# A change to a kernel

A Trainium2 kernel in Tile. Each change is traced through the code before it is run; then its result is given, and at the end why.

## The inputs

From the reference program:

~~~python
kernel_name = 'mk_gnn_preln_d1_gnn_r8_e49cb8'
_drawn_inputs = setup_inputs
def setup_inputs(seed: int=0):
    np.random.seed(seed)
    _w = jnp.asarray
    def _rec_inputs():
        import jax
        import jax.numpy as jnp
        _gk = jax.random.key(seed)
        x = -0.0003713 + 1 * jax.random.normal(jax.random.fold_in(_gk, 1), (6250, 256), jnp.float32)
        src = jax.random.randint(jax.random.fold_in(_gk, 2), (100000,), 0, 6250, jnp.int32)
        dst = jax.random.randint(jax.random.fold_in(_gk, 3), (100000,), 0, 6250, jnp.int32)
        _o = jnp.argsort(dst, stable=True)
        src = src[_o]
        dst = dst[_o]
        return (x, src, dst)
    x, src, dst = _rec_inputs()
    def _L0_gnn_setup():
        import jax, jax.numpy as jnp
        import numpy as np
        N = 6250
        E = 100000
        C = 256
        NOUT = 64
        NL = 4
        def _glorot(key, shape):
            fan_in, fan_out = (shape[-2], shape[-1])
            lim = np.sqrt(6.0 / (fan_in + fan_out)).astype(np.float32)
            return jax.random.uniform(key, shape, jnp.float32, -lim, lim)
        key = jax.random.key(seed)
        ks = jax.random.split(key, 16)
        inp = {'x': jax.random.normal(ks[0], (N, C), jnp.float32), 'src': jax.random.randint(ks[1], (E,), 0, N, jnp.int32), 'dst': jax.random.randint(ks[2], (E,), 0, N, jnp.int32), 'W1s': _glorot(ks[3], (NL - 1, C, C)), 'b1s': jax.random.normal(ks[4], (NL - 1, C), jnp.float32) * 0.01, 'W2s': _glorot(ks[5], (NL - 1, C, C)), 'b2s': jax.random.normal(ks[6], (NL - 1, C), jnp.float32) * 0.01, 'W3s': _glorot(ks[7], (NL - 1, C, C)), 'b3s': jax.random.normal(ks[8], (NL - 1, C), jnp.float32) * 0.01, 'cW1': _glorot(ks[9], (C, C)), 'cb1': jax.random.normal(ks[10], (C,), jnp.float32) * 0.01, 'cW2': _glorot(ks[11], (C, NOUT)), 'cb2': jax.random.normal(ks[12], (NOUT,), jnp.float32) * 0.01, 'cW3': _glorot(ks[13], (NOUT, C)), 'cb3': jax.random.normal(ks[14], (C,), jnp.float32) * 0.01}
        return inp
    _L0_gnn_all = _L0_gnn_setup()
    _L0_gnn_in = {k: v for k, v in _L0_gnn_all.items() if k in ('W1s', 'b1s', 'W2s', 'b2s', 'W3s', 'b3s', 'cW1', 'cb1', 'cW2', 'cb2', 'cW3', 'cb3')}
    del _L0_gnn_all
    return {'x': x, 'src': src, 'dst': dst, 'L0_gnn_W1s': _L0_gnn_in['W1s'], 'L0_gnn_b1s': _L0_gnn_in['b1s'], 'L0_gnn_W2s': _L0_gnn_in['W2s'], 'L0_gnn_b2s': _L0_gnn_in['b2s'], 'L0_gnn_W3s': _L0_gnn_in['W3s'], 'L0_gnn_b3s': _L0_gnn_in['b3s'], 'L0_gnn_cW1': _L0_gnn_in['cW1'], 'L0_gnn_cb1': _L0_gnn_in['cb1'], 'L0_gnn_cW2': _L0_gnn_in['cW2'], 'L0_gnn_cb2': _L0_gnn_in['cb2'], 'L0_gnn_cW3': _L0_gnn_in['cW3'], 'L0_gnn_cb3': _L0_gnn_in['cb3']}
def setup_inputs(seed=0):
    import zlib
    import numpy as np
    out = dict(_drawn_inputs(seed))
    spreads = {}
    factors = {'x': 36.531,
     'L0_gnn_b1s': 64.0,
     'L0_gnn_b2s': 39.015,
     'L0_gnn_b3s': 29.823,
     'L0_gnn_cb1': 200.0,
     'L0_gnn_cb2': 200.0,
     'L0_gnn_cb3': 200.0}
    for name, (base, spread) in spreads.items():
        noise = np.random.default_rng([zlib.crc32(name.encode()), seed]).standard_normal(out[name].shape)
        drawn = base * np.exp(spread * noise) if base else spread * noise
        out[name] = jnp.asarray(drawn.astype(out[name].dtype))
    for name, factor in factors.items():
        out[name] = (out[name] * factor).astype(out[name].dtype)
    return out
~~~

## The kernel

This version passes the check below. Parts that the changes do not touch are left out, as marked.

~~~python
from contextlib import ExitStack
import concourse.bass as bass
import concourse.tile as tile
from concourse import mybir
from concourse.masks import make_identity
from concourse._compat import with_exitstack
F32 = mybir.dt.float32
I32 = mybir.dt.int32
U8 = mybir.dt.uint8
F32R = mybir.dt.float32r
BF16 = mybir.dt.bfloat16
AF = mybir.ActivationFunctionType
OP = mybir.AluOpType
PSUM = bass.MemoryType.PSUM
DRAM = bass.MemoryType.DRAM
P = 128
@with_exitstack
def any_edges(
    ctx: ExitStack,
# ... lines 20 to 33 left out
    cW3: bass.AP,
    cb3: bass.AP,
    out: bass.AP,
):
    nc = tc.nc
    N, C = x.shape
    (E,) = src.shape
    NLAYER = W1s.shape[0]
    NOUT = cW2.shape[1]
    EPS = 1e-5
    KC = C // P
    NT = -(-N // P)
    LAST = N - (NT - 1) * P
# ... lines 47 to 51 left out
    AHEAD = 8
    GN = 4
    groups = [(t, min(GN, NT - t)) for t in range(0, NT, GN)]
    const = ctx.enter_context(tc.tile_pool(name="const", bufs=1))
    dram = ctx.enter_context(tc.tile_pool(name="dram", bufs=1, space=DRAM))
# ... lines 57 to 69 left out
    slots = dram.tile([P * NSLOT, 1], I32, name="slots")
    tables = [dram.tile([N + 1, C], F32, name=f"table{l}") for l in range(NLAYER + 1)]
    for tb in tables:
        nc.scalar.dma_start(out=tb[N:N + 1, :], in_=zrow)
    def rows_io(ap, t0, n, sb, load):
        whole = n if t0 + n < NT or LAST == P else n - 1
        if whole:
            d = ap[t0 * P:(t0 + whole) * P, :].rearrange("(t p) c -> p t c", p=P)
            s = sb[:, :whole, :]
            nc.sync.dma_start(out=s if load else d, in_=d if load else s)
        if whole < n:
            d = ap[(t0 + whole) * P:N, :]
            s = sb[:LAST, whole, :]
            nc.sync.dma_start(out=s if load else d, in_=d if load else s)
    def load_x(pool, t0, n):
        xt = pool.tile([P, GN, C], F32, name="xt", bufs=3)
        if t0 + n == NT and LAST < P:
            nc.vector.memset(xt[:, n - 1, :], 0.0)
        rows_io(x, t0, n, xt, True)
        return xt
    acc3 = acc.rearrange("p (t c) -> p t c", c=C)
    def norm_relu(pool):
        for t0, n in groups:
            xt = load_x(pool, t0, n)
            for i in range(n):
                stats = pool.tile([P, nc.vector.BN_STATS_DIM], F32, name="stats")
                nc.vector.bn_stats(stats, xt[:, i, :])
# ... lines 97 to 103 left out
                nc.vector.tensor_scalar(h, xt[:, i, :], mv[:, 0:1], rstd[:, 0:1],
                                        op0=OP.subtract, op1=OP.mult)
                nc.scalar.activation(acc3[:, t0 + i, :], h, AF.Relu)
            rows_io(tables[0], t0, n, acc3[:, t0:t0 + n, :], False)
    with tc.tile_pool(name="prep", bufs=1) as prep, tc.tile_pool(
        name="norm", bufs=2
    ) as norm, tc.tile_pool(
        name="prep_ps", bufs=2, space=PSUM
    ) as pps, tc.tile_pool(name="prep_ps1", bufs=1, space=PSUM) as pps1:
        fill = prep.tile([P, NSLOT], I32, name="fill")
        nc.vector.memset(fill, N * P)
# ... lines 115 to 121 left out
        nc.vector.memset(src_i, N)
# ... lines 123 to 146 left out
        before = prep.tile([P, P], F32, name="before")
        nc.vector.tensor_scalar(before, before_i, 0.0, None, op0=OP.is_gt)
# ... lines 149 to 153 left out
        for b in range(NB):
            nc.vector.tensor_scalar(eq[:, b, :], hi, float(b), None, op0=OP.is_equal,
                                    op1=OP.add, accum_out=cnt[:, b:b + 1])
# ... lines 157 to 159 left out
        nc.vector.tensor_scalar(tiles_i, tot, float(P - 1), None, op0=OP.add)
        nc.vector.tensor_scalar(tiles_i, tiles_i, 7, None, op0=OP.arith_shift_right)
        tiles = prep.tile([P, NB], F32, name="tiles")
        nc.vector.tensor_copy(tiles, tiles_i)
        ends = prep.tile([P, NB], F32, name="ends")
        nc.vector.tensor_tensor_scan(ends, ones_row[:, :NB], tiles, 0.0, op0=OP.mult, op1=OP.add)
        base = prep.tile([P, NB], F32, name="base")
        nc.vector.tensor_sub(base, ends, tiles)
        nc.vector.tensor_scalar(base, base, float(P), -1.0, op0=OP.mult, op1=OP.add)
        prior = pps1.tile([P, NB], F32, name="prior")
        nc.tensor.matmul(prior, before, cnt, start=True, stop=True)
# ... lines 171 to 174 left out
        nc.vector.tensor_scalar(tt_i[:NB], tot_t[:NB], float(P - 1), None, op0=OP.add)
# ... lines 176 to 184 left out
        for s in range(0, NSLOT, 512):
            w = min(512, NSLOT - s)
            row = pps1.tile([1, 512], F32, name="row")
            nc.tensor.matmul(row[:, :w], ones[:NT, :1], begun[:NT, s:s + w], start=True, stop=True)
            nc.vector.tensor_scalar(off[:, s:s + w], row[:, :w], -1.0, float(C),
                                    op0=OP.add, op1=OP.mult)
        rank = prep.tile([P, EC], F32, name="rank")
        nc.vector.memset(rank, 0.0)
        for b in range(NB):
            run = pps.tile([P, EC], F32, name="run")
            nc.vector.tensor_tensor_scan(run, ones_row, eq[:, b, :], base[:, b:b + 1],
                                         op0=OP.mult, op1=OP.add)
            nc.vector.copy_predicated(rank, eq[:, b, :], run)
        slot = prep.tile([P, EC], I32, name="slot")
# ... lines 199 to 201 left out
        nc.vector.tensor_scalar(slot, slot, 7, None, op0=OP.arith_shift_right)
        addr = prep.tile([P, EC], I32, name="addr")
        nc.vector.scalar_tensor_tensor(addr, lane, float(NSLOT), slot, op0=OP.mult, op1=OP.add)
        scatters = []
        for c in range(EC):
            st = nc.gpsimd.indirect_dma_start(
                out=slots[:, :],
                out_offset=bass.IndirectOffsetOnAxis(ap=addr[:, c:c + 1], axis=0),
# ... lines 210 to 212 left out
            tc.declare_no_dep(st.ins, group="scatter", reason="each edge has a slot of its own")
            tc.add_to_no_dep_group("scatter", st.ins)
            scatters.append(st.ins)
        norm_relu(norm)
        held = prep.tile([P, NSLOT], I32, name="held")
# ... lines 218 to 224 left out
        nc.vector.tensor_scalar(idx, held, 7, None, op0=OP.arith_shift_right)
# ... lines 226 to 228 left out
    wpool = ctx.enter_context(tc.tile_pool(name="weights", bufs=1))
# ... lines 230 to 247 left out
    for l in range(NLAYER):
        layers.append((
# ... lines 250 to 253 left out
    cw3 = wpool.tile([NOUT, C], F32, name="cw3")
    nc.scalar.dma_start(out=cw3, in_=cW3)
    head = (load_w("cw1", cW1), load_b("cb1", cb1), load_w("cw2", cW2), load_b("cb2", cb2),
            cw3, load_bcast("cb3", cb3))
    work = ctx.enter_context(tc.tile_pool(name="work", bufs=2))
    gath = ctx.enter_context(tc.tile_pool(name="gath", bufs=24))
    hots = ctx.enter_context(tc.tile_pool(name="hots", bufs=AHEAD + 4))
    ps_e = ctx.enter_context(tc.tile_pool(name="ps_e", bufs=3, space=PSUM))
    ps_m = ctx.enter_context(tc.tile_pool(name="ps_m", bufs=5, space=PSUM))
    def aggregate(table):
        rows, hot, at = {}, {}, {}
        def ready(j):
            rows[j] = gath.tile([P, C], F32, name="rows")
            nc.gpsimd.indirect_dma_start(
                out=rows[j], out_offset=None, in_=table[:, :],
                in_offset=bass.IndirectOffsetOnAxis(ap=idx[:, j:j + 1], axis=0),
            )
            hot[j] = hots.tile([P, P], F32, name="hot")
            nc.vector.tensor_scalar(hot[j], iota_lo, lo[:, j:j + 1], None, op0=OP.is_equal)
        with tc.manual_schedule(engines={mybir.EngineType.DVE}):
            for j in range(AHEAD):
                ready(j)
            for j in range(NTILE):
# ... lines 277 to 281 left out
                if j + AHEAD < NTILE:
                    ready(j + AHEAD)
                sums = ps_e.tile([P, C], F32, name="sums")
                nc.tensor.matmul(sums, hot.pop(j), rows.pop(j), start=True, stop=True)
                dest = acc[:, bass.ds(at[j % GR], C)]
                nc.vector.tensor_tensor(dest, dest, sums, OP.add)
    def dense(hin, k, w, b, m, width, name):
        mc = -(-m // P)
        mp = min(m, P)
        ht = work.tile([P, KC, GN * P], F32, name=name)
# ... lines 292 to 298 left out
    def mlp(weights, mid, table):
        w1, b1, w2, b2, w3, b3 = weights
        for t0, n in groups:
            width = n * P
            ht = work.tile([P, KC, GN * P], F32, name="ht")
# ... lines 304 to 311 left out
            if table is None:
                xt = load_x(work, t0, n)
                nc.gpsimd.tensor_tensor(xt[:, :n, :], xt[:, :n, :],
                                        b3[:, None, :].to_broadcast([P, n, C]), OP.add)
                o = work.tile([P, GN, C], F32, name="o")
            for i in range(0, n, 2):
                m = min(2, n - i)
                ps = ps_m.tile([P, 2, C], F32, name="ps")
                for q in range(m):
                    cols = slice((i + q) * P, (i + q + 1) * P)
                    if table is None:
                        nc.tensor.matmul(ps[:, q, :], h2[:mid, 0, cols], w3, start=True, stop=True)
                    else:
                        for c in range(KC):
                            nc.tensor.matmul(ps[:, q, :], h2[:, c, cols], w3[:, c, :],
                                             start=(c == 0), stop=(c == KC - 1))
                if table is None:
                    nc.vector.tensor_tensor(o[:, i:i + m, :], ps[:, :m, :], xt[:, i:i + m, :], OP.add)
                else:
                    nc.vector.tensor_tensor(acc3[:, t0 + i:t0 + i + m, :], ps[:, :m, :],
                                            b3[:, None, :].to_broadcast([P, m, C]), OP.add)
            if table is None:
                rows_io(out, t0, n, o, False)
            else:
                rows_io(table, t0, n, acc3[:, t0:t0 + n, :], False)
    for l in range(NLAYER):
        aggregate(tables[l])
        mlp(layers[l], C, tables[l + 1])
    aggregate(tables[NLAYER])
    mlp(head, NOUT, None)
@with_exitstack
def sorted_edges(
    ctx: ExitStack,
# ... lines 345 to 359 left out
    cW3: bass.AP,
    cb3: bass.AP,
    out: bass.AP,
):
    nc = tc.nc
    N, C = x.shape
    (E,) = src.shape
    NLAYER = W1s.shape[0]
    NOUT = cW2.shape[1]
    EPS = 1e-5
    KC = C // P
    NT = -(-N // P)
    LAST = N - (NT - 1) * P
# ... lines 373 to 376 left out
    W = 512
    AHEAD = 3
    BATCH = 4
    Q = P // 4
    TS = 9
    T = 2 * TS
    CUT = (3, 5)
    ROUNDS = [(3, 3), (4, 4), (0, 5), (1, 6), (2, 7), (None, 8)]
# ... lines 385 to 392 left out
    assert gone[-2] == panels[-1] and sorted(
        b + i for b, n in gone[:-2] + gone[-1:] + panels for i in range(n)) == list(range(NT))
    NQ = len(gone)
    PW = 4 * T
    left = [T * sum(n for _, n in gone[:q]) for q in range(NQ + 1)]
    const = ctx.enter_context(tc.tile_pool(name="const", bufs=1))
    dram = ctx.enter_context(tc.tile_pool(name="dram", bufs=1, space=DRAM))
    ps_g = ctx.enter_context(tc.tile_pool(name="ps_g", bufs=1, space=PSUM))
    ps_m = ctx.enter_context(tc.tile_pool(name="ps_m", bufs=2, space=PSUM))
    XY = const.tile([P, NT, 2 * C], F32R, name="XY")
    ident = const.tile([P, P], F32, name="ident")
    clT = const.tile([P, 2, GSUB, NSUB - S0], BF16, name="clT")
    cT, loT = clT[:, 0], clT[:, 1]
    idx = const.tile([P, left[NQ]], I32, name="idx")
    rel = const.tile([P, left[NQ]], F32, name="rel")
    colf = const.tile([P, P], F32, name="colf")
    cols = const.tile([P, HW], BF16, name="cols")
# ... lines 410 to 415 stand in the diff
        whole = n if t0 + n < NT or LAST == P else n - 1
        if whole:
            d = ap[t0 * P:(t0 + whole) * P, :].rearrange("(t p) c -> p t c", p=P)
            s = sb[:, :whole, :]
            nc.sync.dma_start(out=s if load else d, in_=d if load else s)
        if whole < n:
            for r0, r1 in ((0, LAST // 16 * 16), (LAST // 16 * 16, LAST)):
                d = ap[(t0 + whole) * P + r0:(t0 + whole) * P + r1, :]
                s = sb[r0:r1, whole, :]
                nc.sync.dma_start(out=s if load else d, in_=d if load else s)
    def load_w(name, ap, pool, queue, **kw):
        k = ap.shape[0] // P
        w = pool.tile([P, k, ap.shape[1]], F32, name=name, **kw)
        queue.dma_start(out=w, in_=ap.rearrange("(k p) n -> p k n", p=P))
        return w
    def load_biases(pool):
        R = 3 * NLAYER + 2
        rows = pool.tile([R, C], F32, name="brows", bufs=1)
        nc.gpsimd.memset(rows, 0.0)
        r = 0
        for ap in (b1s, cb1, b2s, b3s, cb2):
            n, c = ap.shape if len(ap.shape) == 2 else (1, ap.shape[0])
            nc.scalar.dma_start(out=rows[r:r + n, :c], in_=ap if len(ap.shape) == 2
# ... lines 439 to 441 left out
        def turn():
            ps = ps_m.tile([P, W], F32, name="ps")
            for k in range(KC):
                nc.tensor.transpose(ps[:, k * R:(k + 1) * R], rows[:, k * P:(k + 1) * P],
                                    ident[:R, :R])
            nc.scalar.copy(bias, ps[:, :KC * R].rearrange("p (k r) -> p k r", k=KC))
        n = NLAYER + 1
        return turn, ([bias[:, :, l] for l in range(n)],
                      [bias[:, :, n + l] for l in range(NLAYER)] + [bias[:, :, R - 1]],
                      [bias[:, :, n + NLAYER + l] for l in range(NLAYER)])
    def fused(pool, w3_aps, w1_aps):
        loaded = []
        def load(l):
            if l < NLAYER:
                loaded.append((load_w("w3", w3_aps[l], pool, nc.scalar, bufs=2),
# ... lines 457 to 459 left out
        yield
        for l in range(NLAYER):
            w3, w1 = loaded[l]
            w3t = pool.tile([P, KC, C], F32, name="w3t", bufs=1)
            for k in range(KC):
                ps = ps_m.tile([P, W], F32, name="ps")
                for i in range(KC):
                    nc.tensor.transpose(ps[:, i * P:(i + 1) * P], w3[:, i, k * P:(k + 1) * P],
                                        ident)
                nc.scalar.copy(w3t[:, k, :], ps[:, :C])
            b3b = pool.tile([P, KC, P], F32, name="b3b", bufs=1)
            nc.gpsimd.tensor_copy(b3b, b3[l][:, :, None].to_broadcast([P, KC, P]))
            yield
            w = pool.tile([P, KC + 1, C], F32, name="w31", bufs=1)
            for i in range(KC + 1):
                ps = ps_m.tile([P, W], F32, name="ps")
                for k in range(KC):
                    left = w3t[:, k, i * P:(i + 1) * P] if i < KC else b3b[:, k, :]
                    nc.tensor.matmul(ps[:, :C], left, w1[:, k, :], start=(k == 0),
                                     stop=(k == KC - 1))
                nc.scalar.copy(w[:, i, :], ps[:, :C])
            nc.sync.dma_start(out=w31d[l], in_=w.rearrange("p k c -> p (k c)"))
            load(l + 2)
            yield
    split_e = dram.tile([E + P, 2], F32, name="split_e")
    def look(pool):
# ... lines 486 to 502 left out
        yield
# ... lines 504 to 511 left out
        nc.gpsimd.tensor_scalar(edge, edge, 0.5, None, op0=OP.add)
# ... lines 513 to 516 left out
        for h in range(2):
# ... lines 518 to 521 left out
            nc.vector.tensor_scalar(junk[:NSUB, e0:e1], ps[:NSUB, :e1 - e0], low[:NSUB, 0:1], None,
                                    op0=OP.is_lt, op1=OP.add, accum_out=half[:NSUB, h:h + 1])
        at = pool.tile([P, 1], F32, name="at_f", bufs=1)
        nc.vector.tensor_tensor(at[:NSUB], half[:NSUB, 0:1], half[:NSUB, 1:2], OP.add)
        nc.vector.tensor_scalar(at[:NSUB], at[:NSUB], -1.0, float(P), op0=OP.add, op1=OP.mult)
# ... lines 527 to 537 left out
        nc.vector.scalar_tensor_tensor(two[:U, :, 0], low4[:U], 1.0, hi4[:U],
                                       op0=OP.add, op1=OP.add)
        nc.scalar.copy(two[:U, :, 1], lane[:U])
# ... lines 541 to 546 left out
        nc.gpsimd.indirect_dma_start(
            out=near_i[:NSUB, :], out_offset=None, in_=dst.rearrange("(o e) -> o e", o=1),
# ... lines 549 to 554 left out
        yield
# ... lines 556 to 561 left out
        yield
        near = pool.tile([P, NEAR], F32, name="near", bufs=1)
        nc.vector.tensor_scalar(near[:NSUB], near_i[:NSUB], low[:NSUB, 0:1], None, op0=OP.subtract)
# ... lines 565 to 569 left out
        def windows(q0, q1):
            nc.vector.tensor_scalar(starts[:, q0:q1], less[:NSUB, q0:q1], at[:NSUB, 0:1], 2.0,
                                    op0=OP.add, op1=OP.mult)
            for q in range(q0, q1):
                nc.gpsimd.indirect_dma_start(
                    out=wds[:NSUB, q, :, :].rearrange("p e t -> p (e t)"), out_offset=None,
# ... lines 576 to 579 left out
        for q0, q1, a0, a1 in ((0, 4, 11, 13), (4, 8, 13, 15), (8, 11, 15, 17)):
# ... lines 581 to 583 left out
            for q in range(q0, q1):
                nc.vector.tensor_scalar(junk[:NSUB], near[:NSUB], float(GD * q), None,
                                        op0=OP.is_lt, op1=OP.add, accum_out=less[:NSUB, q:q + 1])
            if q1 < DV:
                windows(q0, q1)
                yield
        nc.vector.tensor_scalar(less[:NSUB, DV:], less[:NSUB, DV:], -0.5, float(NEAR // 2),
                                op0=OP.mult, op1=OP.add)
        windows(8, GSUB)
        first = pool.tile([P, GSUB + 1], F32, name="first", bufs=1)
        nc.vector.tensor_scalar(first[:NSUB], less[:NSUB], at[:NSUB, 0:1], None, op0=OP.add)
        size = pool.tile([P, GSUB], F32, name="size", bufs=1)
        nc.vector.tensor_tensor(size[:NSUB], less[:NSUB, 1:], less[:NSUB, :GSUB], OP.subtract)
        yield
        both = pool.tile([P, 2], F32, name="both", bufs=1)
        sel = pool.tile([P, NQ, PW], F32, name="near_i", bufs=1)
        some = pool.tile([P, NQ, PW], F32, name="rel", bufs=1)
# ... lines 601 to 612 left out
        nc.vector.scalar_tensor_tensor(part[:PW], spread[:PW, :, 1], float(-T), spread[:PW, :, 0],
                                       op0=OP.mult, op1=OP.add)
        for q, (b, _) in enumerate(gone):
            nc.vector.tensor_scalar(part[:PW, q:q + 1], part[:PW, q:q + 1], place[:PW, 0:1],
                                    float(T * P * b), op0=OP.add, op1=OP.add)
# ... lines 618 to 621 left out
        nc.vector.tensor_tensor(skip[:PW], part[:PW], skip[:PW], OP.subtract)
        base = pool.tile([P, NQ], F32, name="base", bufs=1)
        nc.vector.tensor_scalar(base[:PW], spread[:PW, :, 1], -1.0, None, op0=OP.add)
        gds = pool.tile([P, 2, NQ, P], I32, name="near_i", bufs=1)
        gd, gs = gds[:, 0], gds[:, 1]
        for q, (_, n) in enumerate(gone):
            for w, e in ((gd, dst), (gs, src)):
                nc.gpsimd.indirect_dma_start(
                    out=w[:n * T, q, :], out_offset=None, in_=e.rearrange("(o e) -> o e", o=1),
                    in_offset=bass.IndirectOffsetOnAxis(ap=from_i[:n * T, q:q + 1], axis=1),
                )
        yield
        H = GSUB // 4
        for q0 in range(0, GSUB, H):
# ... lines 636 to 640 left out
            for t, o in ((r, cT), (wds[:, q0:q0 + H, :, 1], loT)):
# ... lines 642 to 645 left out
                nc.scalar.copy(o[:, q0:q0 + H, :],
                               ps[:, :H * NSUB].rearrange("p (q s) -> p q s", q=H)[:, :, S0:])
            yield
        fd = pool.tile([P, NQ, P], F32, name="wds", bufs=1)
        fs = pool.tile([P, NQ, P], F32, name="near", bufs=1)
        for q, (_, n) in enumerate(gone):
            nc.vector.tensor_scalar(fd[:n * T, q, :], gd[:n * T, q, :], base[:n * T, q:q + 1], None,
                                    op0=OP.subtract)
            nc.vector.scalar_tensor_tensor(fd[:n * T, q, :], colf[:n * T], skip[:n * T, q:q + 1],
                                           fd[:n * T, q, :], op0=OP.is_ge, op1=OP.mult)
            nc.scalar.copy(fs[:n * T, q, :], gs[:n * T, q, :])
        for t, o in ((fd, rel), (fs, idx)):
            ps = ps_m.tile([P, W], F32, name="ps")
            for q, (_, n) in enumerate(gone):
                nc.tensor.transpose(ps[:, left[q]:left[q + 1]], t[:n * T, q, :],
                                    ident[:n * T, :n * T])
            if o is rel:
                nc.vector.tensor_scalar(o, ps[:, :left[NQ]], -1.0, None, op0=OP.add)
            else:
                nc.vector.tensor_copy(o, ps[:, :left[NQ]])
        yield
# ... lines 667 to 673 left out
        nc.vector.tensor_scalar(size[:NSUB, 0:1], less[:NSUB, GSUB:], less[:NSUB, 0:1],
                                float(TS * P), op0=OP.subtract, op1=OP.is_gt)
        nc.vector.tensor_scalar(size[:NSUB, 1:2], less[:NSUB, Q // GD:Q // GD + 1],
                                less[:NSUB, 0:1], float(CUT[1] * P), op0=OP.subtract, op1=OP.is_gt)
        nc.vector.tensor_scalar(size[:NSUB, 2:3], less[:NSUB, Q // GD:Q // GD + 1],
                                less[:NSUB, 0:1], float(CUT[0] * P), op0=OP.subtract, op1=OP.is_lt)
# ... lines 680 to 684 left out
        nc.vector.tensor_reduce(total, bad[:1, :4], axis=mybir.AxisListType.X, op=OP.add)
        nc.vector.tensor_scalar(good, total, 0.0, None, op0=OP.is_equal)
        yield
    def normed(pool, ps_t, ps_z):
# ... lines 689 to 695 left out
        def load(t0):
# ... lines 697 to 700 left out
            rows_io(x, t0, n, xs[t0], True)
# ... lines 702 to 721 left out
        def turn(s):
            n = pairs[s][1]
            hs = h.pop(s)
# ... lines 725 to 730 left out
            nc.scalar.copy(ht[s][:, :, :n * P],
                           pt.rearrange("p (c n) -> p c n", c=KC)[:, :, :n * P])
        def times(s):
            n = pairs[s][1]
            t = ht.pop(s)
# ... lines 736 to 740 left out
        def high(s):
            i0, n = pairs[s]
            v = zp[s][:, :n * C].rearrange("p (i c) -> p i c", c=C)
            nc.scalar.copy(XY[:, i0:i0 + n, :C], v)
            zs[s] = pool.tile([P, 2, C], F32, name="zs", bufs=3)
            nc.scalar.copy(zs[s][:, :n, :], v)
        def low(s):
            i0, n = pairs[s]
            nc.vector.tensor_tensor(XY[:, i0:i0 + n, C:],
                                    zp.pop(s)[:, :n * C].rearrange("p (i c) -> p i c", c=C),
                                    XY[:, i0:i0 + n, :C].bitcast(F32), OP.subtract)
        def keep(s):
            i0, n = pairs[s]
            rows_io(tables[0], i0, n, zs.pop(s), False)
        for t0 in range(0, 4 * G, G):
            load(t0)
        yield
        for s in range(G):
            moments(s)
        yield
        for s in range(len(pairs) + 5):
            for lag, f in ((3, high), (0, scale), (1, turn), (2, times), (-G, moments), (3, low),
                           (5, keep)):
                if 0 <= s - lag < len(pairs) and (f is not moments or s - lag >= G):
# ... lines 765 to 767 left out
            yield
    with tc.manual_schedule():
        with tc.tile_pool(name="prep", bufs=2) as prep, tc.tile_pool(
            name="ps_t", bufs=2, space=PSUM
        ) as ps_t, tc.tile_pool(name="ps_z", bufs=2, space=PSUM) as ps_z:
            looked = look(prep)
            next(looked)
            rows = normed(prep, ps_t, ps_z)
            next(rows)
# ... lines 777 to 779 left out
            ahead_w = fused(prep, [W3s[l] for l in range(NLAYER)],
                            [W1s[l + 1] for l in range(NLAYER - 1)] + [cW1])
            next(ahead_w)
            next(looked)
# ... lines 784 to 786 left out
            next(looked)
            next(rows)
            turn_biases()
            for _ in ahead_w:
                pass
            for i, _ in enumerate(rows):
                if i < 3 or i % 2 == 0:
                    next(looked, None)
            for _ in looked:
                pass
        work = ctx.enter_context(tc.tile_pool(name="work", bufs=1))
        mat = {}
        weights = {}
        def load_weights(l):
            w2 = load_w("w2", W2s[l] if l < NLAYER else cW2, work, nc.sync)
            if l < NLAYER:
# ... lines 803 to 811 stand in the diff
            weights[l] = w2, w3
        batches = [(p, s, q0) for p, (b0, n) in enumerate(panels)
                   for s in range(2 * b0, 2 * (b0 + n)) for q0 in range(0, GSUB, BATCH)]
        hot = {}
        pairs = {}
        def pair(hots, k):
            if k < len(batches):
                s = batches[k][1]
                pairs[s] = hots.tile([P, 2, GSUB, 2], BF16, name="pairs", bufs=3)
                nc.scalar.copy(pairs[s], clT[:, :, :, s - S0, None].to_broadcast([P, 2, GSUB, 2]))
        def one_hot(o, values, which, n):
            shape = [P, BATCH, n // 2, 2]
            nc.vector.tensor_tensor(
                o.rearrange("p q (n t) -> p q n t", t=2),
                values.rearrange("p (n t) -> p n t", t=2)[:, None, :, :].to_broadcast(shape),
                which[:, :, None, :].to_broadcast(shape), OP.is_equal)
        def low_hot(hots, k):
            if k < len(batches):
                p, s, q0 = batches[k]
                lo = hots.tile([P, BATCH, P], BF16, name="lo", bufs=2)
                one_hot(lo, lanes, pairs[s][:, 1, q0:q0 + BATCH, :], P)
                hot[k] = [lo]
        def high_hot(hots, k):
            if k < len(batches):
                p, s, q0 = batches[k]
                hi = hots.tile([P, BATCH, HW], BF16, name="hi", bufs=2)
                one_hot(hi, cols, pairs[s][:, 0, q0:q0 + BATCH, :], HW)
                hot[k].append(hi)
        def build(hots, ats, ps_b):
            each = GSUB // BATCH
            pair(hots, 0)
            low_hot(hots, 0)
            high_hot(hots, 0)
            step = 0
            for k, (p, s, q0) in enumerate(batches):
                i, half = divmod(s - 2 * panels[p][0], 2)
                if half == 0 and q0 == 0:
                    at = ats.tile([P, NT, P], U8, name="at", bufs=2)
                lo, hi = hot.pop(k)
                if q0 == 0:
                    pair(hots, k + each)
                for q in range(0, BATCH, 2):
                    if q == 0:
                        low_hot(hots, k + 1)
                    elif q == 2:
                        high_hot(hots, k + 1)
# ... lines 858 to 865 left out
                    if step % 4:
                        nc.scalar.copy(o, v)
                    else:
                        nc.vector.tensor_copy(o, v)
                    if half and q0 + q + 2 == GSUB:
                        own = at[:, panels[p][0] + i, :]
                        nc.vector.tensor_tensor(own, own, ident, OP.add)
                        nc.sync.dma_start(out=mats[p][:, i, :], in_=at.rearrange("p h d -> p (h d)"))
                    yield
        CH = 7
        def fetch(l, p):
            n = panels[p][1]
            c = len(mat.setdefault((l, p), [])) * P
            at = chunks.tile([P, 4, CH * P], U8, name="at", bufs=4)
            nc.sync.dma_start(out=at[:, :n, :], in_=mats[p][:, :, c:c + CH * P])
            mat[l, p].extend(at[:, :n, j * P:(j + 1) * P] for j in range(CH))
        due, now, free = [], [0], [0]
        def later(n, fn):
            due.append((now[0] + n, fn))
        def tick():
            now[0] += 1
            run = [f for t, f in due if t <= now[0]]
# ... lines 888 to 899 stand in the diff
                bring()
        def bring():
            while wanted and lent[0] < BACK:
                l, j = wanted.pop(0)
                lent[0] += 1
                z = work.tile([P, 1, C], F32, name="back", bufs=BACK)
                if j == NT - 1 and LAST < P:
                    nc.vector.memset(z, 0.0)
                rows_io(tables[l + 1], j, 1, z, True)
                def back(j=j, z=z):
                    split(j, 1, z)
                    later(1, given)
                later(5, back)
        def given():
            lent[0] -= 1
            bring()
        def mlp(l, b0, n, h1, hurry):
            w = n * P
            end = l == NLAYER
            mid = NOUT if end else C
            mp = min(mid, P)
            start = max(now[0] + 2 - hurry, free[0])
            free[0] = start + (5 + (n + 1) // 2 if hurry else 8)
            h2 = []
            def second(i):
                if i == 0:
                    h2.append(work.tile([P, KC, W], F32, name="h2"))
                ps = ps_m.tile([P, W], F32, name="ps")
                for c in range(KC):
                    nc.tensor.matmul(ps[:mp, :w], weights[l][0][:, c, i * P:i * P + mp],
                                     h1[:, c, :w], start=(c == 0), stop=(c == KC - 1))
                later(2, lambda: nc.scalar.activation(h2[0][:mp, i, :w], ps[:mp, :w], AF.Relu,
                                                      bias=b2[l][:mp, i:i + 1]))
            def third(i):
# ... lines 934 to 940 stand in the diff
                    nc.vector.tensor_tensor(xt[:, :m, :], xt[:, :m, :],
                                            w3[1][:, None, :].to_broadcast([P, m, C]), OP.add)
                ps = ps_m.tile([P, W], F32, name="ps")
                for q in range(m):
                    nodes = slice((i + q) * P, (i + q + 1) * P)
                    o = ps[:, q * C:(q + 1) * C]
                    if end:
                        nc.tensor.matmul(o, h2[0][:mp, 0, nodes], w3[0], start=True, stop=True)
                    else:
                        for c in range(KC):
                            nc.tensor.matmul(o, h2[0][:, c, nodes], w3[:, c, :],
# ... lines 952 to 967 stand in the diff
                    else:
                        for j in blocks:
                            reload(l, j)
                    if sum(1 for k, _ in kept if k == l) == NT:
                        layers[l + 1].begin(now[0])
                        later(1, lambda: load_weights(l + 1))
                later(3 - hurry, store)
            def at(t, fn):
                due.append((t, fn))
            for i in range(-(-mid // P)):
                at(start + i, lambda i=i: second(i))
            for i in range(0, n, 2):
                at(start + 5 - hurry + i // 2, lambda i=i: third(i))
        class Gathered:
            def __init__(self, l):
# ... lines 983 to 985 left out
                self.blocks = [(b, n, i, left[q] + i * T)
                               for q, (b, n) in enumerate(gone) for i in range(n)
                               if l == 0 or (b, n) != panels[-1]]
                self.own = {}
                self.visits = [(g, rounds) for g in range(len(self.blocks)) for rounds in VISITS[l > 0]]
                self.n = len(self.visits)
                self.rows = {}
                self.upto = [0]
                for _, rounds in self.visits:
                    self.upto.append(self.upto[-1] + 2 * len(self.tiles(rounds)))
            @staticmethod
            def tiles(rounds):
                return sorted({k for r in rounds for k in ROUNDS[r] if k is not None})
            def begin(self, t):
                self.first = when[t] + LEAD
                self.pace = (when[self.end] - self.first) / (self.upto[-1] - self.upto[1])
            def send(self, upto):
                while self.sent < min(upto, self.n):
                    g, rounds = self.visits[self.sent]
                    if rounds[0] == 0:
                        b, _, i, _ = self.blocks[g]
                        z = work.tile([P, 1, C], F32, name="own", bufs=3)
                        if b + i == NT - 1 and LAST < P:
                            nc.vector.memset(z, 0.0)
                        rows_io(tables[self.l], b + i, 1, z, True)
# ... lines 1011 to 1021 stand in the diff
            def advance(self):
                if self.first is None:
                    return
                self.send(self.done + ahead[self.l > 0])
                while self.done < self.n and when[min(now[0], len(units))] >= self.first + (
                        self.upto[self.done + 1] - self.upto[1]) * self.pace:
                    self.add()
                    self.send(self.done + ahead[self.l > 0])
            def one_hots(self, v):
                g, rounds = self.visits[v]
# ... lines 1032 to 1038 stand in the diff
                            nc.vector.tensor_tensor(
                                hot[:, i, :, :],
                                colf[:, None, i * Q:(i + 1) * Q].to_broadcast([P, 2, Q]),
                                rel[:, o + k:o + k + TS + 1:TS, None].to_broadcast([P, 2, Q]),
                                OP.is_equal)
            def add(self):
                v = self.done
                g, rounds = self.visits[v]
                b, n, i, _ = self.blocks[g]
                if rounds[0] == 0:
                    self.sums = ps_g.tile([P, W], F32, name="sums")
                if v == 0:
                    self.one_hots(0)
                end = rounds[-1] == len(ROUNDS) - 1
# ... lines 1053 to 1063 stand in the diff
                if end:
# ... lines 1065 to 1071 stand in the diff
                def turn():
                    if g % 2 == 0:
                        self.pt = ps_g.tile([P, KC, 2 * P], F32, name="pt")
                    i = g % 2
                    for c in range(KC):
                        nc.tensor.transpose(self.pt[:, c, i * P:(i + 1) * P],
                                            u[:, c * P:(c + 1) * P], ident)
                    if i == 1 or g == n - 1:
                        for c in range(KC):
                            nc.scalar.activation(h1[:, c, (g - i) * P:(g + 1) * P],
                                                 self.pt[:, c, :(i + 1) * P], AF.Relu,
                                                 bias=b1[self.l][:, c:c + 1])
                    if g == n - 1:
                        mlp(self.l, b, n, h1, b == gone[-1][0])
                later(2 if b == gone[-1][0] else 3, turn)
        EARLY = 8
        PRE = (GSUB * panels[0][1] + EARLY) // 2
        last = [len(panels) - 1 - (l == 0) for l in range(NLAYER + 1)]
        units = [(0, -1, j) for j in range(PRE)] + [
            (l, p, j) for l in range(NLAYER + 1) for p in range(last[l] + 1) for j in range(NT)]
        ahead = [2, 3]
        LEAD, TAIL = 75, 8
        ends = [PRE + NT * sum(k + 1 for k in last[:l + 1]) for l in range(NLAYER + 1)]
        when = [0.0]
        for l, p, _ in units:
            beside = panels[p + 1][1] / 3 if l == 0 and p >= 0 else 0
            when.append(when[-1] + (panels[p][1] + 2 + beside if p >= 0 else 7))
        VISITS = [[[0, 1, 2], [3, 4, 5]], [[0, 1, 2], [3, 4, 5]]]
        layers = [Gathered(l) for l in range(NLAYER + 1)]
        ready, ring = [PRE], {}
        def prepare(u):
            while ready[0] < min(u, len(units)):
                l, p, j = units[ready[0]]
                if l and late is None:
                    return
                if j % CH == 0:
                    while len(mat.get((l, p), ())) < min(NT, j + 3 * CH):
# ... lines 1109 to 1112 left out
                a = rings.tile([P, W], F32R, name="a")
                o = a[:, :n * P].rearrange("p (i d) -> p i d", i=n)
                if l == 0 or j % 2 == 0:
                    nc.scalar.copy(o, mat[l, p][j])
# ... lines 1117 to 1120 left out
        def product(l, p, ps_a, beside):
            b0, n = panels[p]
            w = n * P
            agg = [ps_a.tile([P, W], F32, name="agg") for _ in range(KC)]
            for j in range(NT):
# ... lines 1126 to 1128 left out
                prepare(u + 1 + AHEAD)
                if beside is not None:
                    goal = goals[u - PRE]
                    while built[0] < goal:
                        next(beside)
                        built[0] += 1
                a = ring.pop(u)
# ... lines 1136 to 1141 left out
                if p == last[l]:
                    used.add((l, j))
                    reload(l, j)
            h1 = work.tile([P, KC, W], F32, name="h1", bufs=2)
            hurry = p == last[l]
            for c in range(KC):
                if hurry and c:
                    nc.vector.tensor_scalar(h1[:, c, :w], agg[c][:, :w], b1[l][:, c:c + 1], 0.0,
                                            op0=OP.add, op1=OP.max)
                else:
                    nc.scalar.activation(h1[:, c, :w], agg[c][:, :w], AF.Relu,
                                         bias=b1[l][:, c:c + 1])
            mlp(l, b0, n, h1, hurry)
        load_weights(0)
        total = GSUB * sum(n for _, n in panels)
        built, goals = [0], []
        for l, p, j in units[PRE:PRE + NT * (last[0] + 1)]:
            need = GSUB * sum(n for _, n in panels[:p + 1])
            front = (GSUB * panels[p + 1][1]) * min(j + 1, NT - 2 * CH - 3) // (NT - 2 * CH - 3)
            even = GSUB * panels[0][1] + EARLY + (
                total - GSUB * panels[0][1] - EARLY) * (p * NT + j + 1) // ((last[0] + 1) * NT - 2)
            goals.append(min(total, max(need + front, even)))
        late = None
        chunks = ctx.enter_context(tc.tile_pool(name="chunks", bufs=1))
# ... lines 1166 to 1172 stand in the diff
            layers[0].begin(0)
            layers[0].send(ahead[0])
            beside = build(hots, ats, ps_b)
            while now[0] < PRE:
                for _ in range(2):
                    next(beside)
                    built[0] += 1
                tick()
                layers[0].advance()
                if built[0] == GSUB * panels[0][1]:
                    for _ in range(3):
                        fetch(0, 0)
            for p in range(last[0] + 1):
# ... lines 1186 to 1193 stand in the diff
                product(l, p, ps_a, None)
        while due:
            tick()
            layers[NLAYER].advance()
@with_exitstack
def kernel_body(
    ctx: ExitStack,
    tc: tile.TileContext,
    x: bass.AP,
    src: bass.AP,
    dst: bass.AP,
    W1s: bass.AP,
    b1s: bass.AP,
    W2s: bass.AP,
# ... lines 1208 to 1214 left out
    cW3: bass.AP,
    cb3: bass.AP,
    out: bass.AP,
):
    nc = tc.nc
    keep = ctx.enter_context(tc.tile_pool(name="keep", bufs=1))
    good = keep.tile([1, 1], I32, name="good")
    rest = (x, src, dst, W1s, b1s, W2s, b2s, W3s, b3s, cW1, cb1, cW2, cb2, cW3, cb3, out)
# ... lines 1223 to 1230 left out
def kernel(**inputs):
# ... lines 1232 to 1236 left out
    for name in _INS:
        a = _np.ascontiguousarray(inputs[name])
        arrays[f"in_{name}_dram"] = a
        args.append(nc.dram_tensor(f"in_{name}_dram", a.shape, mybir.dt.from_np(a.dtype), kind="ExternalInput").ap())
    shape, dtype = _OUT
    args.append(nc.dram_tensor("out_0_dram", shape, mybir.dt.from_np(_np.dtype(dtype)), kind="ExternalOutput").ap())
# ... lines 1243 to 1246 left out
~~~

## The check

Each version is built for the chip and then run in the instruction-level simulator with its race detector on. The run must end, and the outputs must be finite and agree with the reference within bounds. A version can fail by a data race, a semaphore race, a deadlock, NaN or inf, wrong values, a read of memory that it has not written, or a refusal by the build. The simulator fills memory that was never written with NaN and refuses most reads of bytes that still belong to an earlier tile. Tile gives a tile its slot at its first write; tiles of one tag take their slots in the order in which the code first writes them, while other ready work may be reordered; a deadlock over slots is found when the kernel is built. The race detector takes semaphore waits and drains, with what follows from them, as order. Queue order serves between TensorE's matmuls and transposes, except in the row-tile case below; on another engine it does not order a compute instruction's write after an earlier compute instruction's read, whatever the distance. It also counts as data races, when nothing orders them, two engines on one PSUM bank and 32-partition quadrant, reads included; two matmuls from different row tiles of one tiling mode into one bank and quadrant; and two Pool instructions in which different Q7 cores both read or both write the same 16 partitions, the cores being counted from each operand's start partition. A wait on an engine's compute instruction covers its earlier compute instructions. Most reads of SBUF or PSUM bytes last written under another tensor's name are refused, padding included.

## Change 1, to the kernel above

~~~diff
--- before.py
+++ after.py
@@ -410,6 +410,7 @@
     lanes = const.tile([P, P], BF16, name="lanes")
     eps = const.tile([P, 1], F32, name="eps")
     tables = [dram.tile([N, C], F32, name=f"table{l}") for l in range(NLAYER + 1)]
+    thirds = [dram.tile([N, 3 * C], BF16, name=f"thirds{l}") for l in range(1, NLAYER + 1)]
     w31d = [dram.tile([P, (KC + 1) * C], F32, name=f"w31_{l}") for l in range(NLAYER)]
     mats = [dram.tile([P, n, NT * P], U8, name=f"mat{p}") for p, (_, n) in enumerate(panels)]
     def rows_io(ap, t0, n, sb, load):
@@ -803,9 +804,9 @@
                 w3 = work.tile([P, KC + 1, C], F32, name="w3")
                 nc.sync.dma_start(out=w3.rearrange("p k c -> p (k c)"), in_=w31d[l])
             else:
-                w3 = late.tile([NOUT, C], F32, name="cw3", bufs=1)
-                nc.sync.dma_start(out=w3, in_=cW3)
-                row = late.tile([P, C], F32, name="cb3r", bufs=1)
+                w3 = work.tile([P, KC + 1, C], F32, name="w3")
+                nc.sync.dma_start(out=w3[:NOUT, 0, :], in_=cW3)
+                w3, row = w3[:NOUT, 0, :], w3[:, 1, :]
                 nc.sync.dma_start(out=row, in_=bass.AP(tensor=cb3.tensor, offset=cb3.offset,
                                                        ap=[[0, P], [1, C]]))
                 w3 = (w3, row)
@@ -888,12 +889,44 @@
             due[:] = [(t, f) for t, f in due if t > now[0]]
             for f in run:
                 f()
+            one_step()
         used, kept, wanted, lent = set(), set(), [], [0]
         BACK = 3
         def split(j, m, z):
             nc.scalar.copy(XY[:, j:j + m, :C], z[:, :m, :])
             later(1, lambda: nc.vector.tensor_tensor(XY[:, j:j + m, C:], z[:, :m, :],
                                                      XY[:, j:j + m, :C].bitcast(F32), OP.subtract))
+        thirding, waiting = [], []
+        def in_thirds(l, j, z, of):
+            tri = work.tile([P, 1, 3 * C], BF16, name="tri", bufs=2)
+            t = [tri[:, 0, i * C:(i + 1) * C] for i in range(3)]
+            nc.scalar.copy(t[0], z)
+            yield
+            left = work.tile([P, C], F32, name="left", bufs=1)
+            nc.vector.tensor_tensor(left, z, t[0], OP.subtract)
+            yield
+            nc.scalar.copy(t[1], left)
+            yield
+            nc.vector.tensor_tensor(t[2], left, t[1], OP.subtract)
+            rows_io(thirds[l - 1], j, 1, tri, False)
+        def one_step():
+            for a in list(thirding):
+                a[1] += 1
+                if next(a[0], True):
+                    thirding.remove(a)
+            if waiting and (not thirding or thirding[-1][1] > 2):
+                a = waiting.pop(0)
+                job = in_thirds(*a)
+                next(job)
+                thirding.append([job, 1, a[3]])
+        def finish_thirds(upto):
+            while any(a[-1] <= upto for a in thirding + waiting):
+                one_step()
+        made = [0]
+        def rows_tile():
+            made[0] += 1
+            finish_thirds(made[0] - 3)
+            return work.tile([P, 2, C], F32, name="zz", bufs=3)
         def reload(l, j):
             if (l, j) in used and (l, j) in kept and l < NLAYER:
                 wanted.append((l, j))
@@ -934,7 +967,7 @@
                 m = min(2, n - i)
                 w3 = weights[l][1]
                 if end:
-                    xt = late.tile([P, 2, C], F32, name="xt", bufs=3)
+                    xt = late.tile([P, 2, C], F32, name="xt", bufs=2)
                     if b0 + i + m == NT and LAST < P:
                         nc.vector.memset(xt[:, m - 1, :], 0.0)
                     rows_io(x, b0 + i, m, xt, True)
@@ -952,16 +985,20 @@
                                              start=(c == 0), stop=(c == KC - 1))
                 v = ps[:, :m * C].rearrange("p (q c) -> p q c", c=C)
                 if end:
-                    z = late.tile([P, 2, C], F32, name="z", bufs=2)
+                    z = rows_tile()
                     later(2, lambda: nc.vector.tensor_tensor(z[:, :m, :], v, xt[:, :m, :], OP.add))
                     later(4, lambda: rows_io(out, b0 + i, m, z, False))
                     return
-                z = work.tile([P, 2, C], F32, name="zz", bufs=3)
+                z = rows_tile()
+                of = made[0]
                 later(2, lambda: nc.vector.tensor_tensor(
                     z[:, :m, :], v, w3[:, KC:, :].to_broadcast([P, m, C]), OP.add))
                 def store():
+                    blocks = range(b0 + i, b0 + i + m)
+                    waiting.extend((l + 1, j, z[:, j - b0 - i, :], of) for j in blocks)
+                    if hurry:
+                        finish_thirds(of)
                     rows_io(tables[l + 1], b0 + i, m, z, False)
-                    blocks = range(b0 + i, b0 + i + m)
                     kept.update((l, j) for j in blocks)
                     if all((l, j) in used for j in blocks):
                         split(b0 + i, m, z)
@@ -1011,11 +1048,15 @@
                         self.own[g] = z
                     for k in self.tiles(rounds):
                         for h in range(2):
-                            t = gath.tile([P, C], F32, name="rows")
+                            if self.l:
+                                t = gath.tile([P, 3 * C], BF16, name="rows")
+                            else:
+                                t = gath.tile([P, C], F32, name="rows")
                             self.rows[g, h, k] = t
                             o = self.blocks[g][3] + h * TS + k
                             nc.gpsimd.indirect_dma_start(
-                                out=t, out_offset=None, in_=tables[self.l][:, :],
+                                out=t, out_offset=None,
+                                in_=thirds[self.l - 1][:, :] if self.l else tables[0][:, :],
                                 in_offset=bass.IndirectOffsetOnAxis(ap=idx[:, o:o + 1], axis=0),
                             )
                     self.sent += 1
@@ -1032,7 +1073,7 @@
                 o = self.blocks[g][3]
                 self.hots = {}
                 for r in rounds:
-                    hot = work.tile([P, 2, 2, Q], F32, name="hot", bufs=6)
+                    hot = gath.tile([P, 2, 2, Q], BF16 if self.l else F32, name="hot", bufs=6)
                     for i, k in enumerate(ROUNDS[r]):
                         if k is not None:
                             self.hots[r, i] = hot[:, i, :, :]
@@ -1053,11 +1094,19 @@
                 for r in rounds:
                     for h in range(2):
                         for m, k in enumerate(ROUNDS[r]):
-                            if k is not None:
-                                nc.tensor.matmul(
-                                    self.sums[(2 * h + m) * Q:(2 * h + m + 1) * Q, :C],
-                                    self.hots[r, m][:, h, :], self.rows[g, h, k], start=(r == 0),
-                                    stop=(r == (len(ROUNDS) - 2 if m == 0 else len(ROUNDS) - 1)))
+                            if k is None:
+                                continue
+                            o = self.sums[(2 * h + m) * Q:(2 * h + m + 1) * Q, :]
+                            t = self.rows[g, h, k]
+                            stop = r == (len(ROUNDS) - 2 if m == 0 else len(ROUNDS) - 1)
+                            if self.l:
+                                nc.tensor.matmul(o, self.hots[r, m][:, h, :], t[:, :2 * C],
+                                                 start=(r == 0), stop=False)
+                                nc.tensor.matmul(o[:, :C], self.hots[r, m][:, h, :], t[:, 2 * C:],
+                                                 start=False, stop=stop)
+                            else:
+                                nc.tensor.matmul(o[:, :C], self.hots[r, m][:, h, :], t,
+                                                 start=(r == 0), stop=stop)
                 self.done += 1
                 if self.done < self.n:
                     self.one_hots(self.done)
@@ -1065,7 +1114,11 @@
                     self.finish(b, n, i, self.sums, self.own.pop(g))
             def finish(self, b, n, g, sums, own):
                 u = work.tile([P, C], F32, name="u", bufs=1)
-                later(1, lambda: nc.vector.tensor_tensor(u, sums[:, :C], own[:, 0, :], OP.add))
+                def gather_up():
+                    nc.vector.tensor_tensor(u, sums[:, :C], own[:, 0, :], OP.add)
+                    if self.l:
+                        nc.vector.tensor_tensor(u, sums[:, C:], u, OP.add)
+                later(1, gather_up)
                 if g == 0:
                     self.h1 = work.tile([P, KC, W], F32, name="h1", bufs=2)
                 h1 = self.h1
@@ -1166,7 +1219,7 @@
         with tc.tile_pool(name="hots", bufs=1) as hots, tc.tile_pool(
             name="ats", bufs=1
         ) as ats, tc.tile_pool(name="rings", bufs=AHEAD + 2) as rings, tc.tile_pool(
-            name="gath", bufs=24
+            name="gath", bufs=22
         ) as gath, tc.tile_pool(
             name="ps_a", bufs=2, space=PSUM
         ) as ps_a, tc.tile_pool(name="ps_b", bufs=2, space=PSUM) as ps_b:
@@ -1186,8 +1239,8 @@
                 product(0, p, ps_a, beside)
             assert next(beside, None) is None and built[0] == total
         late = ctx.enter_context(tc.tile_pool(name="late", bufs=1))
-        rings = ctx.enter_context(tc.tile_pool(name="rings2", bufs=AHEAD + 4))
-        gath = ctx.enter_context(tc.tile_pool(name="gath2", bufs=26))
+        rings = ctx.enter_context(tc.tile_pool(name="rings2", bufs=AHEAD + 3))
+        gath = ctx.enter_context(tc.tile_pool(name="gath2", bufs=23))
         ps_a = ctx.enter_context(tc.tile_pool(name="ps_a2", bufs=4, space=PSUM))
         for l in range(1, NLAYER + 1):
             for p in range(last[l] + 1):
~~~

### Trace

1. The hunks in order:
- `thirds`: three DRAM tiles [6250, 768] BF16, for layers 1 to NLAYER.
- `load_weights`, end branch: `cw3` and `cb3r` leave `late` and use tag `w3` of `work`.
- `tick` calls `one_step()`; new `in_thirds`, `one_step`, `finish_thirds`, `rows_tile`; new tags `tri` (bufs 2) and `left` (bufs 1). Tag `zz` keeps bufs 3.
- `third`: `xt` goes to bufs 2; the end result takes a `zz` tile; `store` queues thirds.
- `send`: rows are [P, 768] BF16 from `thirds` for l >= 1.
- `one_hots`: `hot` moves from `work` to `gath`, BF16 for l >= 1.
- `add`: two matmuls per one-hot for l >= 1, on 512 and 256 columns of `sums`.
- `finish`: a second VectorE add of `sums[:, C:]`.
- Pools: gath 24 to 22, rings2 7 to 6, gath2 26 to 23.

2. Arithmetic of the split. `t[0]` is bf16(z), `left = z - t[0]`, `t[1]` is bf16(left), `t[2]` is bf16(left - t[1]). Three 8-bit significands cover an fp32 significand nearly whole. The first matmul sends `t[:, :2*C]` to columns 0-511: t0 sums in 0-255, t1 sums in 256-511. The second adds `t[:, 2*C:]` to columns 0-255. `gather_up` forms sums[:, :C] + own, then adds sums[:, C:]. All three parts are counted once.

3. PSUM flags. `sums` is [P, 512] F32, exactly one bank. Each output covers 32 partitions at (2h+m)*32, one quadrant. Round 0 is (3, 3), so all four quadrants get `start=True` once, on the 512-wide matmul; it clears and then sets all 512 columns. The next matmul has `start=False` and adds on 0-255. Does the missing stop on columns 256-511 matter? The Trainium skill's PSUM page says `last_mm` has no observable effect on hardware, and that the hardware allows a synchronised read of a partial sum. K is 128 for all of them, so there are no different row tiles. The two matmuls share a bank on one engine, in program order. For l = 0 only `o[:, :C]` is written, and only `sums[:, :C]` is read; `sums[:, C:]` is read under `if self.l`. Closed.

4. Operand legality. `hot` and `rows` are both BF16 for l >= 1 and both F32 for l = 0. Each VectorE add in `gather_up` has one PSUM input. The second reads and writes `u`; it follows the first through a tracked dependency. The `turn` transposes of `u` come at `later(2)` or `later(3)`, after `later(1, gather_up)`.

5. Pipeline of `one_step` by hand. Start: count 1, t0 copied. Step 2: `left` written. Step 3: t1 copied from `left`; `thirding[-1][1] > 2` holds, so job B starts with its own `tri`. Step 4: job A, first in the list, reads `left` for t2 and stores; then job B writes its `left`. The single slot is rewritten only after A's last read has been issued. A is removed because `next(a[0], True)` returns True on exhaustion, while a yield returns None. Job C starts when B reaches 3, after A's store was issued, so two `tri` slots serve. The local name `left` in `in_thirds` does not touch the outer list.

6. Is `z` still intact when a delayed job reads it? Tile m takes the slot of tile m-3. `rows_tile` increments `made` and calls `finish_thirds(made[0] - 3)`, issuing every queued job of tile m-3 before tile m exists. Could tile m-3 not be queued yet? Queuing happens in `store`, 3 ticks after `third` (2 in a hurry). One mlp makes at most two tiles, at t and t+1. The next starts through `free[0]` at least 6 ticks on, or 8 after a calm one. A normal mlp starting at s has thirds at s+5, s+6 and stores at s+8, s+9; a hurried follower has its first third at s+12. So m-3 is always stored. Closed.

7. In a hurry, `store` is due at the same tick as the add that writes `z`. The add was put in `due` first and `run` keeps list order, so z is written before `finish_thirds(of)` reads it. The last two entries of `due` need no other order.

8. Are all rows of `thirds` written before the first gather? `layers[l + 1].begin` needs NT blocks in `kept`, so it comes in the layer's last store. That store belongs to the last product panel (`hurry = p == last[l]`) or to the last gathered group (`b == gone[-1][0]`); both are hurried. `finish_thirds(of)` runs before `kept.update`, and flushes all lower numbers as well. Index: `(l + 1, ...)` leads to `thirds[l]`; the reader uses `thirds[self.l - 1]` with self.l = l+1, the same tile. `rows_io` stores rows 0-95 and 96-105 of the last block (LAST = 6250 - 6144 = 106), so all 6250 rows exist. The gathers are issued after those stores and depend on the DRAM tile.

9. Slots of `rows`. Visits use 4 and 5 tiles, times two: 8 and 10 rows. In phase 1 `ahead` is 2, giving 18 rows against 22. In phase 2 three visits hold 26 or 28 against 23. Do gathers then wait for matmuls written later? Yes, up to 5 of them. Gather 24 needs a row of the visit at `done`. Those matmuls need rows already ahead of it on the Pool queue, one-hots from VectorE and `sums`. No printed phase 2 work besides gathers stands on Pool; the lines of `prepare` after `nc.scalar.copy(o, ...)` are left out. A Pool copy there could close a cycle, but with 26 slots the 28-row case already left 2 gathers waiting in the same way, and that version ends. Waiting rows need only the first 5 releases of visit `done`, never a later visit. Closed, with a small remainder.

10. `hot` in `gath`: 3 per visit, bufs 6. Does any outlive the phase 1 pool? The layer 0 pacing ends at `when[self.end]`; its definition is left out, but the same pool already held the rows that those matmuls read. The last visit makes no further one-hots (`if self.done < self.n`).

11. End weights. The new `w3` tile is [P, KC+1, C]; plane 0 rows 0-63 and plane 1 are loaded. The tuple's right side is evaluated on the tile before rebinding. Reads are `w3[0]` with 64 rows and `w3[1]`; plane 2 is never read. `load_weights` runs one tick after the last store of the previous layer, past every issued read of the old `w3`. `xt` at bufs 2: two per mlp, both read before the next mlp's. Rings2 at 6: `prepare(u+1+AHEAD)` keeps 4 live.

12. Space, change in bytes per partition. `work`: +3072 (tri) +1024 (left) -3072 (hot) = +1024. Phase 1 gath: 22*1024 + 6*512 = 25600 against 24576, +1024; total +2048. Phase 2: gath2 is 23*1536 + 6*256 = 36864 against 26624, +10240; rings2 -2048; late -1024 -1024 -2048 -4096 = -8192; with work, +1024. The total cannot be formed because pool contents are left out, and growth is small.

13. Weighing. No step leads to a failure. The riskiest new access is the gather from `thirds`, closed by `finish_thirds(of)` ahead of `kept.update`; next is the delayed read of `z`, closed by `finish_thirds(made[0] - 3)`. What remains is unseen space slack and the deeper waiting on the Pool queue. The forecast is a pass.

Verdict before the run: it passes the check (chance of passing: 84 in 100).

### Result

The version passed the check. It also gave the right result on a Trainium2 chip.

## Why change 1 passed

A near version deadlocked:

~~~text
DeadlockException: Deadlock detected!
Tile left_3076 (needed by I-3077, InstTensorTensor from kernel.py::906) is waiting for a slot of tag 'left' (without tag= or offset=, a tile's tag is its name) of pool 'work' (bufs=1); all of that tag's slots are held by left_3052.
Tile tri_3078 (needed by I-3079, InstTensorCopy from kernel.py::903) is waiting for a slot of tag 'tri' (without tag= or offset=, a tile's tag is its name) of pool 'work' (bufs=2); all of that tag's slots are held by tri_3034, tri_3054.
[cut]
~~~

From that version to this one:

~~~diff
--- before.py
+++ after.py
@@ -915,5 +915,5 @@
                 if next(a[0], True):
                     thirding.remove(a)
-            if waiting and (not thirding or thirding[-1][1] > 1):
+            if waiting and (not thirding or thirding[-1][1] > 2):
                 a = waiting.pop(0)
                 job = in_thirds(*a)
@@ -1220,5 +1220,5 @@
             name="ats", bufs=1
         ) as ats, tc.tile_pool(name="rings", bufs=AHEAD + 2) as rings, tc.tile_pool(
-            name="gath", bufs=18
+            name="gath", bufs=22
         ) as gath, tc.tile_pool(
             name="ps_a", bufs=2, space=PSUM
@@ -1241,5 +1241,5 @@
         late = ctx.enter_context(tc.tile_pool(name="late", bufs=1))
         rings = ctx.enter_context(tc.tile_pool(name="rings2", bufs=AHEAD + 3))
-        gath = ctx.enter_context(tc.tile_pool(name="gath2", bufs=22))
+        gath = ctx.enter_context(tc.tile_pool(name="gath2", bufs=23))
         ps_a = ctx.enter_context(tc.tile_pool(name="ps_a2", bufs=4, space=PSUM))
         for l in range(1, NLAYER + 1):
~~~

The place most easily broken is the hand-ordered pipeline of `in_thirds`, where `left` has one slot and `tri` two. Under `tc.manual_schedule()` the code order stands. A slot frees only after its tile's last reader, so where that reader and the first write that needs the slot are on the same engine, as for `left`, the reader must come before that write.

`thirding[-1][1] > 2` ensures this. A has count 1 at its start, writes `left` at 2 and copies `t[1]` at 3, and only then does B start. At the next call A, first in the list, reads `left` for `t[2]` and issues its store. B then writes its own `left`. C starts when B reaches 3, after A has finished with `tri`.

With `> 1`, B starts when A reaches 2. At the next call A only copies `t[1]`, and B already writes a new `left`, while A's final subtract comes one call later. The same call starts C, which needs a third `tri`. The message shows both: `left_3076` waits on `left_3052`, and `tri_3078` waits on `tri_3034` and `tri_3054`. The rule comes from the code's order and the message.

The `gath` and `gath2` counts also differ, but the uncut part of the message names neither pool. No run tests those counts alone.

The trace in hindsight. The forecast was right. Step 5 decided it: it follows the counts 1, 2, 3 and the list order, and finds that "The single slot is rewritten only after A's last read has been issued". That is exactly what the near version loses. Step 13 ranks other accesses as riskier, but its closures of them agree with the code.



Step 9 leans partly on the old version ending and on left-out lines of `prepare`. Step 8 rests on unprinted parts of `gone`, step 10 on an unprinted `self.end`, and step 12 on unseen pool contents. The pass settles the open doubts about total space and about the gathers waiting for `rows` slots.

To carry over. When a change interleaves generator steps over tags with few slots under a manual schedule, write out consecutive calls for two or three jobs and check that, where the two are on the same engine, each tile's last reader is issued before the first write that reuses its slot.
